# A change to a kernel

A Trainium2 kernel in raw Bass. Each change is traced through the code before it is run; then its result is given, and at the end why.

## The inputs

From the reference program:

~~~python
kernel_name = 'mk_perceiver_d1_seqx_r4_5c6122'
~~~

The reference program's inputs, by name, type and shape:

~~~text
x: float32 [8, 64, 256]
ctx_1024: float32 [8, 1601, 256]
L0_xattn_Wq: float32 [256, 256]
L0_xattn_bq: float32 [256]
L0_xattn_Wk: float32 [256, 256]
L0_xattn_bk: float32 [256]
L0_xattn_Wv: float32 [256, 256]
L0_xattn_bv: float32 [256]
L0_xattn_Wo: float32 [256, 256]
L0_xattn_bo: float32 [256]
L0_attn_key: float32 [4, 512, 256]
L0_attn_value: float32 [4, 512, 256]
L0_attn_in_proj_weight: float32 [768, 256]
L0_attn_out_proj_weight: float32 [256, 256]
L0_ffn_Wg: float32 [256, 8]
L0_ffn_bg: float32 [8]
L0_ffn_W1: float32 [8, 256, 1024]
L0_ffn_b1: float32 [8, 1024]
L0_ffn_W2: float32 [8, 1024, 256]
L0_ffn_b2: float32 [8, 256]
~~~

## The kernel

This version passes the check below. Parts that the changes do not touch are left out, as marked.

~~~python
from contextlib import ExitStack
import concourse.bass as bass
from concourse import mybir
F32 = mybir.dt.float32
F32R = mybir.dt.float32r
BF16 = mybir.dt.bfloat16
ACT = mybir.ActivationFunctionType
ALU = mybir.AluOpType
AX = mybir.AxisListType
P = 128
B, Q, D = 8, 64, 256
S = 1601
H, DK = 16, 16
DC = D // P
HG = P // DK
G = H // HG
PAIRS = HG // 2
TOK = B * Q
TT = TOK // P
KT = -(-S // P)
ROWS = [min(P, S - P * k) for k in range(KT)]
CW = 402
CH = [0, 400, 800, S - CW]
NC = len(CH)
EDGE = [0] + [c + CW for c in CH]
ROW_TILES = 2
RT = P // ROW_TILES
RH = HG // ROW_TILES
E, HID = 8, 1024
HC = HID // P
EPS = 1e-5
SCALE = 0.25
FAR = -1e30
STEPS = 2 * KT
CONST_DMAS, LATE_DMAS = 2, 7
CONSTS_MADE = 3
RING_BANKS = range(2, 7)
LATE_BANKS = range(4, 7)
SUM_PIECES = 4
K_UNITS = G * NC
PIECES = 4
PIECE = DC * HID // PIECES
K_AT = {k: [k] for k in range(K_UNITS)}
V_AT = {3: [0, 1]} | {k: [k - 2] for k in range(4, KT)}
def in_order(counts):
    return {k: range(sum(n for j, n in counts.items() if j < k), sum(n for j, n in counts.items() if j <= k))
            for k in counts}
M_PAIRS = K_UNITS * PAIRS // ROW_TILES
M_AT = in_order({1: 2, 2: 2, 3: 2, 4: 1, 5: 2, 6: 2, 7: 1, 8: 2, 9: 2})
SPLIT_AT = {2: (1, 3), 6: (2, 0), 8: (2, 1), 11: (2, 2)}
FIRST_ORDER = [
# ... lines 52 to 57 left out
    [("M", 8), ("M", 9), ("K", 6), ("V", 3)],
    [("M", 10), ("M", 11), ("K", 7), ("V", 4)],
    [("M", 12), ("M", 13), ("V", 5), ("V", 6), ("M", 14), ("M", 15)],
    [("V", 7), ("V", 8), ("V", 9), ("X", 0), ("X", 1), ("V", 10)],
]
FIRST_STEPS = len(FIRST_ORDER)
FIRST_SPLIT = {1: [(0, 1)], 2: [(0, 2)], 4: [(0, 3)], 9: [(1, 0)]}
FIRST_V_SPLIT_AT = 2
SPLIT_BY_POOL = [(0, 2), (0, 3)]
WARM_UP = (6, 12)
FIRST_TILE_SPLIT = {0: (1, 1), 1: (1, 2)}
REST_STATS_AT = 0
REST_CHAIN = {3: ["p1"], 5: ["r1"], 6: ["p2"], 8: ["r2"], 9: ["p3"], 11: ["r3"]}
SHIFT_AT = KT - 1
FIND_SHIFT_AT = KT - 3
OWN_V = {0: 11, 1: 12}
LAST_V_AT = 1
CHAIN_AT = {3: ["y1"], 5: ["xt1"], 6: ["qk", "v"], 8: ["s0"], 10: ["st00", "st01"], 12: ["s1"], 13: ["st10", "st11"],
            15: ["o0"], 16: ["o1"], 18: ["y2"], 20: ["xt2"], 21: ["router"], 24: ["gt"], 25: ["b2"]}
CHAIN_AT_LAST = {2: ["y1"], 4: ["xt1"], 5: ["qk", "v"], 7: ["s0"], 8: ["st00", "st01"], 10: ["s1"],
                 11: ["st10", "st11"], 12: ["o0", "o1"], 14: ["y2"], 16: ["xt2"], 17: ["router"], 19: ["gt"],
                 20: ["b2"]}
CHAIN_ALONE = {1: ["y1"], 2: ["xt1"], 3: ["qk"], 5: ["s0", "s1", "v"], 6: ["st00", "st01"], 7: ["st10", "st11"],
               8: ["o0", "o1"], 9: ["y2"], 11: ["xt2"], 12: ["router"], 15: ["gt"], 16: ["b2"]}
ALONE_BANKS = [6, 2, 7, 3]
DONE_TILES = TT - 1
FIRST_HIDDEN = {0: [0, 1], 1: [2], 3: [3, 4], 9: [5, 6], 11: [7]}
FIRST_SPLIT_H = {0: [0, 1], 2: [2], 6: [3], 7: [4], 10: [5], 11: [6], 12: [7]}
FIRST_OUTPUT = {1: [0], 2: [1], 8: [2, 3, 4], 11: [5], 12: [6, 7]}
SECOND_HI_AT, SECOND_LO_AT = 4, 7
EXP_FROM, EXP_TO = 5, (7, 12)
LAST_ROWS_AT = 13
SPLIT_W_AT = [5, 6, 7, 8, 9, 10, 11, 12]
def both_tiles(pairs):
    return [("M", ROW_TILES * u + r) for u in pairs for r in range(ROW_TILES)]
READ_BY_ACT = {"p1", "p2", "p3", "v", "V", "VL", "X", "xt1", "qk", "st00", "st01", "st10", "st11", "xt2", "router", "gt"}
class Units:
    def __init__(self, before, batch_after, chain, own=True, after_shift=len(V_AT[SHIFT_AT]), banks=RING_BANKS,
                 late_banks=None):
        chain = chain or {}
        self.chain = chain
        self.after_shift = after_shift
        self.before = before
        self.at = {}
# ... lines 102 to 112 left out
        self.bank = [late_banks[n % len(late_banks)] if late_banks and n >= self.early else banks[n % len(banks)]
                     for n in range(len(order))]
    def counts(self, n):
        a = sum(self.by_act[:n])
        return n, a, n - a
    def bank_of(self, n):
        return self.bank[n]
    def total(self):
        return self.counts(len(self.by_act))
    def wait_filled(self, eng, sem, n):
        eng.wait_ge(sem, self.before[0] + n + 1)
    def wait_read_act(self, eng, by_act, kind):
        n = next(n for s in range(STEPS) for n, k, _ in self.at[s] if k == kind)
        eng.wait_ge(by_act, self.before[1] + self.counts(n + 1)[1])
    def wait_shift(self, eng, by_act, bi):
        if bi == 0:
            eng.wait_ge(by_act, self.before[1] - self.after_shift)
        else:
            n = max(n for s in range(KT) for n, kind, _ in self.at[s] if kind == "X")
            eng.wait_ge(by_act, self.before[1] + self.counts(n + 1)[1])
    def wait_keys(self, eng, by_dve, bi):
        if bi == 0:
            eng.wait_ge(by_dve, self.before[2])
        else:
            n = max(n for s in range(KT) for n, kind, _ in self.at[s] if kind == "K")
            eng.wait_ge(by_dve, self.before[2] + self.counts(n + 1)[2])
    def wait_free(self, eng, by_act, by_dve, n):
        same = [m for m in range(n) if self.bank[m] == self.bank[n]]
        if not same:
            if n == 0 and not (isinstance(self.before[1], int) and self.before[1] == 0):
                eng.wait_ge(by_act, self.before[1])
                eng.wait_ge(by_dve, self.before[2])
            return
        a, d = self.counts(same[-1] + 1)[1:]
        if self.by_act[same[-1]]:
            eng.wait_ge(by_act, self.before[1] + a)
        else:
            eng.wait_ge(by_dve, self.before[2] + d)
    def wait_early(self, eng, by_act, by_dve):
        a, d = self.counts(self.early)[1:]
        eng.wait_ge(by_act, self.before[1] + a)
        eng.wait_ge(by_dve, self.before[2] + d)
def alternate(a, b):
    row = []
    while a or b:
        row += a[:1] + b[:1]
        a, b = a[1:], b[1:]
    return row
def step_units(k, own, following, chain):
    m = both_tiles(M_AT.get(k, [])) if following else []
    if following and k == SHIFT_AT:
        m = [("X", g) for g in range(G)]
    others = [("K", u) for u in K_AT.get(k, [])] if following else []
    others += [(c, 0) for c in chain]
    row = m + others
    ahead = len(m[:ROW_TILES])
    row += [("VL", OWN_V[k])] if own and k in OWN_V else []
    row += [("V", u) for u in V_AT.get(k, [])] if following else []
    return ahead, row
def unit_of_max(u):
    c, rest = divmod(u, G * PAIRS)
    g, rest = divmod(rest, PAIRS)
    i, r = divmod(rest, ROW_TILES)
    width = EDGE[c + 1] - EDGE[c]
    return c, g, r * (PAIRS // ROW_TILES) + i, width + width % 2
def add(a, b, times=1):
    return tuple(x + times * y for x, y in zip(a, b))
def runs():
# ... lines 181 to 183 left out
        row = [u for kind, n in units for u in (both_tiles([n]) if kind == "M" else [(kind, n)])]
        prologue.at[s] = [(len(order) + i, *r) for i, r in enumerate(row)]
        order += [kind for kind, _ in row]
    prologue.by_act = [k in READ_BY_ACT for k in order]
    prologue.bank = [RING_BANKS[n % len(RING_BANKS)] for n in range(len(order))]
    first = Units(prologue.total(), 2, REST_CHAIN, after_shift=1)
    start = add(first.before, first.total())
    middle_total = Units(start, 2, CHAIN_AT).total()
    def middle(t):
        return Units(add(start, middle_total, t - 1), 2, CHAIN_AT)
    last = Units(add(start, middle_total, TT - 2), 1, CHAIN_AT_LAST, late_banks=LATE_BANKS)
    tail = Units(add(last.before, last.total()), 0, CHAIN_ALONE, False, banks=ALONE_BANKS)
    return prologue, first, middle, last, tail
PROLOGUE, FIRST, MIDDLE, LAST, TAIL = runs()
def perceiver_kernel(nc, x, ctx_t, w_t, wg_t, biases, bo_row, bg_row, w1, b1, w2, b2, eye, masks, causal, out):
    stack = ExitStack()
    with stack:
        def sem(name):
            return stack.enter_context(nc.semaphore(name))
        def sb(name, shape, dt=F32, where=stack):
            return where.enter_context(nc.sbuf_tensor(name, shape, dt))
# ... lines 205 to 207 left out
        ones_f = sb("ones_f", [P, P])
# ... lines 209 to 216 left out
        bo_all = sb("bo_all", [1, D])
# ... lines 218 to 221 left out
        x_all = sb("x_all", [P, TT, D])
# ... lines 223 to 225 left out
        w_sb = sb("w_sb", [P, 6, DC, D])
        causal_sb = sb("causal_sb", [P, Q])
        causal_bf = sb("causal_bf", [P, Q], BF16)
        o_t = sb("o_t", [P, G, P])
# ... lines 230 to 253 left out
        earlier = sb("earlier", [P, E, E])
# ... lines 255 to 295 left out
        bank = stack.enter_context(nc.psum_tensor("bank", [P, 8, 512], F32))
        O = 7
# ... lines 298 to 310 left out
        xn_ready = sem("xn_ready")
# ... lines 312 to 325 left out
        read_dve = sem("read_dve")
# ... lines 327 to 345 left out
        tile_done = sem("tile_done")
        w_in = [sem(f"w_in{i}") for i in range(2)]
        w_hi_done = sem("w_hi_done")
        w_split = sem("w_split")
        h_psum = sem("h_psum")
        h_ready = sem("h_ready")
        h_split = sem("h_split")
        y_chunk = sem("y_chunk")
        y_taken = sem("y_taken")
        stored = sem("stored")
        block = stack.enter_context(nc.Block())
        def chunk_of_all(e, c):
            return (e + 1) * HC + c
        def score_bank(b, k):
            return ROW_TILES * (k % 2) if isinstance(b, int) and b == B - 1 else 0
        def is_first(b):
            return isinstance(b, int) and b == 0
        def split_lo(engine, eng, b, c):
            eng.wait_ge(ctx_hi_done, b * NC + c + 1)
            engine.tensor_tensor(ctx_lo[:, :, EDGE[c]:EDGE[c + 1]], ctx_raw[:, c % 2, :, 0:EDGE[c + 1] - EDGE[c]],
                                 ctx_hi[:, :, EDGE[c]:EDGE[c + 1]].bitcast(F32),
                                 ALU.subtract).then_inc(ctx_lo_done, 1)
# ... lines 368 to 381 left out
        def _(sp):
            sp.dma_start(x_all[:, 0:1, :], x[:, 0:1, :]).then_inc(x_in, 16)
            def load(b, c):
                if not (is_first(b) and c < 2):
                    sp.wait_ge(ctx_lo_done, b * NC + c - 1)
                sp.dma_start(ctx_raw[:, c % 2, :, 0:EDGE[c + 1] - EDGE[c]],
                             ctx_t[b, :, :, EDGE[c]:EDGE[c + 1]]).then_inc(ctx_in[c % 2], 16)
            def load_expert(e, i):
                sp.dma_start(raw_sb[i][:, 0], w1[e]).then_inc(w_in[i], 16)
                sp.dma_start(raw_sb[i][:, 1], w2[e]).then_inc(w_in[i], 16)
            sp.dma_start(ident[:, :], eye).then_inc(consts_in, 16)
            sp.dma_start(bias_sb[:, :, :], biases).then_inc(consts_in, 16)
            load(0, 0)
            sp.dma_start(w_raw[:, 0], w_t[:, 6]).then_inc(k_weights_in, 16)
            sp.dma_start(w_sb[:, 0], w_t[:, 0]).then_inc(weights_in, 16)
            load(0, 1)
            sp.dma_start(w_raw[:, 1], w_t[:, 7]).then_inc(v_weights_in, 16)
            for dst, src in ((bo_sb[:, :], bo_row), (bg_sb[:, :], bg_row), (wg_sb[:, :, :], wg_t),
                             (b1_sb[:, :, :], b1), (b2_sb[:, :], b2), (causal_sb[:, :], causal)):
                sp.dma_start(dst, src).then_inc(late_in, 16)
            load(0, 2)
            sp.dma_start(x_all[:, 1:TT, :], x[:, 1:TT, :]).then_inc(rest_in, 16)
            load(0, 3)
            sp.dma_start(w_sb[:, 1:6], w_t[:, 1:6]).then_inc(late_in, 16)
            for c in range(NC):
                load(1, c)
            with sp.Fori(1, TT) as t:
                for bi in range(2):
                    for c in range(NC):
                        load(2 * t + bi, c)
            sp.wait_ge(scores_done, (B - 1) * KT + LAST_V_AT + 2)
            load_expert(0, 0)
            load_expert(1, 1)
            with sp.Fori(1, E // 2) as p:
                for i in range(2):
                    sp.wait_ge(w_split, (2 * p + i - 1) * 2 * PIECES)
                    load_expert(2 * p + i, i)
            sp.wait_ge(y_taken, E)
            sp.dma_start(out, x_all[:, :, :]).then_inc(stored, 16)
            sp.wait_ge(stored, 16)
        @block.gpsimd
        def _(pool):
            nc.gpsimd.memset(zero[:, :], 0.0).then_inc(consts_made, 1)
            nc.gpsimd.memset(neg_half[:, :], -0.5).then_inc(exponent_made, 1)
            nc.gpsimd.memset(ones_bf[:, :], 1.0).then_inc(consts_made, 1)
            nc.gpsimd.memset(ones_f[:, :], 1.0).then_inc(consts_made, 1)
            pool.dma_start(mask_sb[:, :], masks).then_inc(mask_in, 16)
            pool.wait_ge(exponent_made, 1)
            def inverse_root(n, first=0, width=1):
                pool.wait_ge(stats_ready, n)
                at = slice(first, first + width)
                nc.gpsimd.tensor_tensor(rstd[:, at], var_eps[:, at], neg_half[:, at],
                                        ALU.pow).then_inc(rstd_ready, 1)
            inverse_root(1)
            pool.wait_ge(weights_hi_done, 2)
            pool.wait_ge(kv_weights_split, 1)
            nc.gpsimd.tensor_tensor(wv_lo[:, :, :], w_raw[:, 1], wv_hi[:, :, :].bitcast(F32),
                                    ALU.subtract).then_inc(kv_weights_split, 1)
            for b, c in SPLIT_BY_POOL:
                pool.wait_ge(ctx_lo_done, b * NC + c)
                split_lo(nc.gpsimd, pool, b, c)
            pool.wait_ge(consts_made, CONSTS_MADE)
            pool.wait_ge(rstd_ready, 1)
            def tile(t, more, chain):
                for s in range(STEPS):
                    bi, k = divmod(s, KT)
                    b = 2 * t + bi
                    if not more == bi == 1:
                        sum_probabilities(nc.gpsimd, pool, b, k, s, SUM_PIECES)
                    if t == 0 and s == REST_STATS_AT:
                        inverse_root(2, 1, TT - 1)
                    if "y1" in chain.get(s, []):
                        inverse_root(2 * t + 1)
                    if "y2" in chain.get(s, []):
                        inverse_root(2 * t + 2)
            tile(0, 2, {})
            for t in range(1, TT - 1):
                tile(t, 2, CHAIN_AT)
            tile(TT - 1, 1, CHAIN_AT_LAST)
            inverse_root(2 * TT + 1)
            inverse_root(2 * TT + 2)
        @block.scalar
        def _(act):
            def split_hi(b, c):
                act.wait_ge(ctx_in[c % 2], 16 * (2 * b + c // 2 + 1))
                nc.scalar.activation(ctx_hi[:, :, EDGE[c]:EDGE[c + 1]], ctx_raw[:, c % 2, :, 0:EDGE[c + 1] - EDGE[c]],
                                     ACT.Copy).then_inc(ctx_hi_done, 1)
            def queries_hi(src, t):
                for g in range(G):
                    nc.scalar.activation(q_hi[:, 2 * t:2 * t + 2, g, :],
                                         src[:, g * P:g * P + P].rearrange("p (b q) -> p b q", b=2),
                                         ACT.Identity, bias=bias_sb[:, 0, g:g + 1]).then_inc(q_hi_done, 1)
            def unit(units, n, kind, u, t, b, parity):
                if kind[0] == "r" and kind != "router":
                    units.wait_filled(act, filled, n)
                    queries_hi(bank[:, units.bank_of(n), :], int(kind[1]))
                    return
                if kind == "M" or kind in ("y1", "s0", "s1", "o0", "o1", "y2", "b2"):
                    return
                src = bank[:, units.bank_of(n), :]
                units.wait_filled(act, filled, n)
                if kind == "K":
                    c, g = divmod(u, G)
                    nc.scalar.activation(k_hi[parity][:, g, EDGE[c]:EDGE[c + 1]], src[:, EDGE[c] - CH[c]:CW],
                                         ACT.Identity, bias=bias_sb[:, 1, g:g + 1]).then_inc(k_hi_done, 1)
                elif kind in ("V", "VL"):
                    nc.scalar.activation(v_sb[0:ROWS[u], u * D:u * D + D], src[0:ROWS[u], 0:D],
                                         ACT.Copy).then_inc(read_act, 1)
                elif kind == "X":
                    nc.scalar.activation(shift_rows[:, parity, u, :], src, ACT.Copy,
                                         scale=1.0 / RT).then_inc(read_act, 1)
                elif kind == "xt1" or kind[0] == "p":
                    nc.scalar.activation(xn_t[:, :, :].rearrange("p c n -> p (c n)"), src[:, 0:D],
                                         ACT.Copy).then_inc(read_act, 1)
                elif kind == "qk":
                    nc.scalar.activation(k2_t[:, :, :], src[:, G * P:2 * G * P].rearrange("p (g n) -> p g n", g=G),
                                         ACT.Copy)
                    nc.scalar.activation(q2_t[:, :, :], src[:, 0:G * P].rearrange("p (g n) -> p g n", g=G),
                                         ACT.Copy, scale=SCALE).then_inc(read_act, 1)
                elif kind == "v":
                    nc.scalar.activation(v2[:, :], src[:, 0:D], ACT.Copy).then_inc(read_act, 1)
                elif kind.startswith("st"):
                    bi, g = int(kind[2]), int(kind[3])
                    rows = slice(bi * Q, bi * Q + Q)
                    nc.scalar.activation(probs2[rows, g * 512:g * 512 + 512], src[rows, :], ACT.Exp)\
                        .then_inc(read_act, 1)
                elif kind == "xt2":
                    nc.scalar.activation(xn_t[:, :, :].rearrange("p c n -> p (c n)"), src[:, 0:D],
                                         ACT.Copy).then_inc(read_act, 1)
                    act.wait_ge(read_act, units.before[1] + units.counts(n + 1)[1])
                    nc.scalar.activation(xn2_hi[:, :, bass.ds(t * P, P)], xn_t[:, :, :], ACT.Copy)\
                        .then_inc(xn2_hi_done, 1)
                elif kind == "router":
                    act.wait_ge(negmax_ready, t + 1)
                    nc.scalar.activation(logits[:, :], src[:, 0:E], ACT.Exp, bias=row_max[:, :],
                                         accum_out=row_sum[:, :]).then_inc(read_act, 1)
                elif kind == "gt":
                    nc.scalar.activation(gates_t[:, :], src[0:E, 0:P], ACT.Copy).then_inc(read_act, 1)
            def step(units, s, t, b, parity):
                for n, kind, u in units.at[s]:
                    if not (kind == "X" and units is not PROLOGUE):
                        unit(units, n, kind, u, t, b, parity)
            def prepare(k):
                for b, c in FIRST_SPLIT.get(k, []):
                    split_hi(b, c)
                if k == FIRST_V_SPLIT_AT:
                    act.wait_ge(v_weights_in, 16)
                    weights_hi(1, wv_hi)
                step(PROLOGUE, k, 0, 0, 0)
            def weights_hi(w, dst):
                nc.scalar.activation(dst[:, :, :], w_raw[:, w], ACT.Copy).then_inc(weights_hi_done, 1)
# ... lines 533 to 546 left out
            def split_w(i, count, j):
                w, part = divmod(j, PIECES)
                if j == 0:
                    act.wait_ge(w_in[i], count)
                at = slice(part * PIECE, part * PIECE + PIECE)
                nc.scalar.activation(w_hi[i][:, w, at], raw_sb[i][:, w, at], ACT.Copy).then_inc(w_hi_done, 1)
            def gelu(e, c, n, at, width, wait):
                act.wait_ge(h_psum, n + 1)
                if wait:
                    act.wait_ge(h_split, n - 1)
                nc.scalar.activation(h_raw[:, c % 2, 0:width], bank[:, at, 0:width],
                                     ACT.Gelu, bias=b1_sb[:, bass.ds(e, 1), c:c + 1].rearrange("p a b -> p (a b)"))\
                    .then_inc(h_ready, 1)
# ... lines 560 to 586 left out
            def alone(s):
                for m, kind, u in TAIL.at[s]:
                    unit(TAIL, m, kind, u, TT - 1, B, 0)
            def use_table(function):
                nc.scalar.activation(warm[:, :], zero[:, :], function)
# ... lines 592 to 603 left out
            def last_rows():
                for c in range(HC):
                    alone(LAST_ROWS_AT + c)
                    gelu(0, c, chunk_of_all(0, c), c % 3, P, True)
                    if c < PIECES:
                        split_w(1, 32, PIECES + c)
            def experts(p, more):
                for i in range(2):
                    e = 2 * p + i
                    if is_first(e):
                        last_rows()
                        continue
                    for c in range(HC):
                        if is_first(p) and c < 2:
                            alone(LAST_ROWS_AT + HC + c)
                        gelu(e, c, chunk_of_all(e, c), c % 4, TOK, True)
                        if i == 0 or more:
                            if c == PIECES:
                                act.wait_ge(y_chunk, chunk_of_all(e, 0))
                            split_w((i + 1) % 2, 32 * (p + 1 + i), c)
            experts(0, True)
# ... lines 625 to 628 left out
        def _(dve):
            links = [0, 0]
            def link(ins):
                links[0] += 1
                ins.then_inc(dve_step, 1)
                dve.wait_ge(dve_step, links[1] + links[0])
            def statistics(src, at=0):
                link(nc.vector.bn_stats(stats[:, at, :], src))
                nc.vector.memset(unused[:, :], 0.0)
                link(nc.vector.bn_aggr(mean_var[:, at, :], stats[:, at, :]))
            def normalize(dst, src, n, done, at=0):
                dve.wait_ge(rstd_ready, n)
                nc.vector.tensor_scalar(dst, src, mean_var[:, at, 0:1], rstd[:, at:at + 1], ALU.subtract,
                                        ALU.mult).then_inc(done, 1)
            def own_heads(src, read, count):
                both = src.rearrange("p (w s q) -> p w s q", w=2 * G, s=2)
                link(nc.vector.tensor_scalar(odd, both[:, :, 1, :], mask_sb[:, HG + 1:HG + 2], None, ALU.mult))
                nc.vector.scalar_tensor_tensor(out=own, in0=both[:, :, 0, :], scalar=mask_sb[:, HG:HG + 1],
                                               in1=odd, op0=ALU.mult, op1=ALU.add).then_inc(read, 1)
                dve.wait_ge(read, count)
            def divide_heads(dst, done):
                link(nc.vector.reciprocal(own[:, G:2 * G, :], own[:, G:2 * G, :]))
                nc.vector.tensor_tensor(dst, own[:, 0:G, :], own[:, G:2 * G, :], ALU.mult).then_inc(done, 1)
            def on_diagonal(dst, values, done):
                nc.vector.tensor_tensor(dst, ident[:, :].unsqueeze(1).broadcast_to([P, G * PAIRS, P]),
                                        values.unsqueeze(2).broadcast_to([P, G * PAIRS, P]), ALU.mult).then_inc(done, 1)
            def spread_own_queries(bi, dst):
                nc.vector.tensor_tensor(
                    dst[:, :, :, :], q2_t[:, :, bi * Q:bi * Q + Q].unsqueeze(2).broadcast_to([P, G, HG, Q]),
                    mask_sb[:, 0:HG].unsqueeze(1).unsqueeze(3).broadcast_to([P, G, HG, Q]),
                    ALU.mult).then_inc(qbd2_ready, 1)
            def spread_queries(b, parity, which=None):
                mask = row_mask[:, :].unsqueeze(1).unsqueeze(3).broadcast_to([P, G, RH, Q])
                for part, dst, done in ((q_hi, qbd_hi, qbd_hi_ready), (q_lo, qbd_lo, qbd_ready)):
                    if which and dst is not which:
                        continue
                    values = part[:, bass.ds(b, 1)].rearrange("p b g q -> p (b g) q").bitcast(F32)
                    nc.vector.tensor_tensor(dst[:, parity], values.unsqueeze(2).broadcast_to([P, G, RH, Q]),
                                            mask, ALU.mult).then_inc(done, 1)
            def queries_lo(src, t, done):
                dve.wait_ge(q_hi_done, G * t + G)
                for g in range(G):
                    nc.vector.scalar_tensor_tensor(
                        out=q_lo[:, 2 * t:2 * t + 2, g, :], in0=src[:, g * P:g * P + P].rearrange("p (b q) -> p b q", b=2),
                        scalar=bias_sb[:, 0, g:g + 1], in1=q_hi[:, 2 * t:2 * t + 2, g, :].bitcast(F32), op0=ALU.add,
                        op1=ALU.subtract).then_inc(q_split if g < G - 1 else done, 1)
            def unit(units, n, kind, u, t, b, parity):
                src = bank[:, units.bank_of(n), :]
                if kind[0] == "r" and kind != "router":
                    queries_lo(src, int(kind[1]), read_dve)
                    return
                if kind == "K":
                    c, g = divmod(u, G)
                    dve.wait_ge(k_hi_done, b * K_UNITS + u + 1)
                    nc.vector.scalar_tensor_tensor(
                        out=k_lo[parity][:, g, EDGE[c]:EDGE[c + 1]], in0=src[:, EDGE[c] - CH[c]:CW],
                        scalar=bias_sb[:, 1, g:g + 1], in1=k_hi[parity][:, g, EDGE[c]:EDGE[c + 1]].bitcast(F32),
                        op0=ALU.add, op1=ALU.subtract).then_inc(read_dve, 1)
                elif kind == "router":
                    units.wait_filled(dve, filled, n)
                    nc.vector.tensor_reduce(row_max[:, :], src[:, 0:E], AX.X, ALU.max, negate=True)\
                        .then_inc(negmax_ready, 1)
                elif kind == "xt2":
                    dve.wait_ge(xn2_hi_done, t + 1)
                    nc.vector.tensor_tensor(xn2_lo[:, :, bass.ds(t * P, P)], xn_t[:, :, :],
                                            xn2_hi[:, :, bass.ds(t * P, P)].bitcast(F32), ALU.subtract)\
                        .then_inc(xn2_split, 1)
                if kind in READ_BY_ACT or kind == "K":
                    return
                units.wait_filled(dve, filled, n)
                if kind == "M":
                    c, g, j, width = unit_of_max(u)
                    nc.vector.tensor_reduce(maxes[:, g * PAIRS + j, c:c + 1], src[:, 0:width], AX.X,
                                            ALU.max).then_inc(read_dve, 1)
                elif kind in ("y1", "y2"):
                    x_tile = x_all[:, bass.ds(t, 1), :].rearrange("p a n -> p (a n)")
                    nc.vector.tensor_tensor(x1[:, :], src[:, 0:D], x_tile if kind == "y1" else x1[:, :],
                                            ALU.add).then_inc(read_dve, 1)
                elif kind in ("s0", "s1"):
                    nc.vector.tensor_tensor(masked[:, :, :], src.rearrange("p (n k) -> p n k", k=Q),
                                            causal_sb[:, :].unsqueeze(1).broadcast_to([P, G * PAIRS, Q]),
                                            ALU.add).then_inc(read_dve, 1)
                elif kind in ("o0", "o1"):
                    bi = int(kind[1])
                    own_heads(src, read_dve, units.before[2] + units.counts(n + 1)[2])
                    divide_heads(o2_t[:, :, bi * Q:bi * Q + Q], o2_ready)
                elif kind == "b2":
                    x_tile = x_all[:, bass.ds(t, 1), :].rearrange("p a n -> p (a n)")
                    nc.vector.tensor_tensor(x_tile, x1[:, :], src[:, 0:D], ALU.add).then_inc(read_dve, 1)
                    nc.vector.memset(unused[:, :], 0.0).then_inc(tile_done, 1)
            def after_units(units, s, *kinds):
                for n, kind, _ in units.at[s]:
                    if kinds and kind not in kinds:
                        continue
                    if kind in ("y1", "y2", "s0", "s1"):
                        dve.wait_ge(read_dve, units.before[2] + units.counts(n + 1)[2])
                    if kind in ("y1", "y2"):
                        statistics(x1[:, :])
                        nc.vector.tensor_scalar(var_eps[:, 0:1], mean_var[:, 0, 1:2], EPS, None,
                                                ALU.add).then_inc(stats_ready, 1)
                    elif kind in ("s0", "s1"):
                        link(nc.vector.tensor_reduce(neg_max2[:, :], masked[:, :, :], AX.X, ALU.max, negate=True))
# ... lines 731 to 747 left out
            def chain_between(units, s, t):
# ... lines 749 to 761 left out
                if "router" in before:
                    route(units, t)
            def variances(first, last):
                for t in range(first, last):
                    statistics(x_all[:, t, :], t)
                nc.vector.tensor_scalar(var_eps[:, first:last], mean_var[:, first:last, 1], EPS, None,
                                        ALU.add).then_inc(stats_ready, 1)
            dve.wait_ge(x_in, 16)
            variances(0, 1)
            normalize(xn[:, :], x_all[:, 0, :], 1, xn_ready)
            def find_shift():
                link(nc.vector.tensor_reduce(neg_max[:, :], maxes[:, :, :], AX.X, ALU.max, negate=True))
                on_diagonal(shift[:, :, :], neg_max[:, :], shift_ready)
            def prepare(k):
                if k == FIRST_STEPS - 1:
                    dve.wait_ge(read_dve, PROLOGUE.total()[2])
                    find_shift()
                    queries_lo(bank[:, 1, :], 0, q_split)
                    dve.wait_ge(q_split, G)
                    spread_queries(0, 0, qbd_lo)
                for b, c in FIRST_SPLIT.get(k, []):
                    if (b, c) not in SPLIT_BY_POOL:
                        split_lo(nc.vector, dve, b, c)
                for n, kind, u in PROLOGUE.at[k]:
                    unit(PROLOGUE, n, kind, u, 0, 0, 0)
# ... lines 787 to 805 left out
            def split_w(i, n, j):
                w, part = divmod(j, PIECES)
                at = slice(part * PIECE, part * PIECE + PIECE)
                dve.wait_ge(w_hi_done, n + 1)
                nc.vector.tensor_tensor(w_lo[i][:, w, at], raw_sb[i][:, w, at], w_hi[i][:, w, at].bitcast(F32),
                                        ALU.subtract).then_inc(w_split, 1)
            last_rest = max(n for s in range(KT) for n, kind, _ in FIRST.at[s] if kind[0] == "r")
            rest_queries_read = FIRST.before[2] + FIRST.counts(last_rest + 1)[2]
            def tile(t, units, more, chain):
                for s in range(STEPS):
# ... lines 816 to 819 left out
                    if k == 0 and more > bi:
                        if not is_first(b):
                            dve.wait_ge(scores_done, b * KT)
                            dve.wait_ge(q_split, G + TT - 1)
                            dve.wait_ge(read_dve, rest_queries_read)
                        spread_queries(b + 1, (bi + 1) % 2)
                    if k == 1 and not is_first(b):
# ... lines 827 to 829 left out
                    if k == FIND_SHIFT_AT and more > bi:
                        n = max(n for j in range(s) for n, kind, _ in units.at[j] if kind == "M")
                        dve.wait_ge(read_dve, units.before[2] + units.counts(n + 1)[2])
                        find_shift()
                    for m, kind, u in units.at[s]:
# ... lines 835 to 862 left out
            divide_heads(o_t[:, :, Q:2 * Q], o_ready)
            def gated_sum(e, first, last, at):
                for t in range(first, last):
                    ins = nc.vector.scalar_tensor_tensor(
                        out=x_all[:, t, :], in0=bank[:, at + t // 2, (t % 2) * D:(t % 2) * D + D],
                        scalar=gates[:, t, bass.ds(e, 1)], in1=x_all[:, t, :], op0=ALU.mult, op1=ALU.add)
                ins.then_inc(y_taken, 1)
            def split_h(c, n, width, wait):
                dve.wait_ge(h_ready, n + 1)
                if wait:
                    dve.wait_ge(y_chunk, n - 3)
                link(nc.vector.tensor_copy(h_hi[:, c % 4, 0:width], h_raw[:, c % 2, 0:width]))
                nc.vector.tensor_tensor(h_lo[:, c % 4, 0:width], h_raw[:, c % 2, 0:width],
                                        h_hi[:, c % 4, 0:width].bitcast(F32), ALU.subtract).then_inc(h_split, 1)
            def alone(s):
                for m, kind, u in TAIL.at[s]:
                    unit(TAIL, m, kind, u, TT - 1, B, 0)
                    if kind == "s0":
                        after_units(TAIL, s, "s0")
                after_units(TAIL, s, "y1", "y2", "s1")
                chain_between(TAIL, s, TT - 1)
# ... lines 884 to 890 left out
            def last_rows():
                for c in range(HC):
                    alone(LAST_ROWS_AT + c)
                    split_h(c, chunk_of_all(0, c), P, True)
                    if c < PIECES:
                        split_w(1, 3 * PIECES + c, PIECES + c)
            def experts(p, more):
                for i in range(2):
                    e = 2 * p + i
                    if is_first(e):
                        last_rows()
                        continue
                    for c in range(HC):
                        if is_first(p) and c < 2:
                            alone(LAST_ROWS_AT + HC + c)
                        split_h(c, chunk_of_all(e, c), TOK, True)
                        if i == 0 or more:
                            split_w((i + 1) % 2, (e + 1) * 2 * PIECES + c, c)
                        if c == 2:
                            dve.wait_ge(y_chunk, chunk_of_all(e, 0))
                            gated_sum(e - 1, 0, TT, 4 + 2 * ((i + 1) % 2))
            experts(0, True)
            start = links[0]
            per = 2 * HC
            with dve.Fori(1, E // 2 - 1) as p:
                links[0] = start
                links[1] = (p - 1) * per
                experts(p, True)
            links[:] = [start + (E // 2 - 2) * per, 0]
            experts(E // 2 - 1, False)
            dve.wait_ge(y_chunk, chunk_of_all(E, 0))
            gated_sum(E - 1, 0, TT, 6)
        @block.tensor
        def _(pe):
            def split_product(dst, pairs, start=True, stop=True, **more):
                n = 0
                for (a_hi, a_lo), (b_hi, b_lo) in pairs:
                    for lhs, rhs in ((a_hi, b_hi), (a_hi, b_lo), (a_lo, b_hi)):
                        n += 1
                        last = nc.tensor.matmul(dst, lhs, rhs, start=(start and n == 1),
                                                stop=(stop and n == 3 * len(pairs)), **more)
                return last
            def weigh_heads(dst_bank, at, lhs, p_rows, start, stop, place):
                for g in range(G):
                    for j in range(PAIRS):
                        m = place(g, j)
                        ins = nc.tensor.matmul(dst_bank[32 * j:32 * j + 32, (at + g) * P:(at + g + 1) * P], lhs(g, j),
                                               p_rows[:, m * P:(m + 1) * P],
                                               start=(start and g == 0), stop=stop, skip_group_check=True)
                return ins
            def by_group(g, j):
                return g * PAIRS + j
            def by_row_tile(g, j):
                r, i = divmod(j, PAIRS // ROW_TILES)
                return (r * G + g) * (PAIRS // ROW_TILES) + i
            def transposes(dst):
                for c in range(DC):
                    ins = nc.tensor.transpose(dst[:, c * P:c * P + P], xn[:, c * P:c * P + P], ident[:, :])
                return ins
            def own_queries_of(dst):
                for g in range(G):
                    for c in range(DC):
                        ins = nc.tensor.matmul(dst[:, g * P:g * P + P], w_sb[:, 0, c, g * P:g * P + P], xn_t[:, c, :],
                                               start=(c == 0), stop=(c == DC - 1))
                return ins
            def unit(units, n, kind, u, t, b, parity):
                dst = bank[:, units.bank_of(n), :]
                units.wait_free(pe, read_act, read_dve, n)
                if kind == "K":
                    c, g = divmod(u, G)
# ... lines 961 to 979 left out
                elif kind == "M":
# ... lines 981 to 984 left out
                        pe.wait_ge(qbd_hi_ready, b + 1)
                    rows = slice(RT * r, RT * r + RT)
                    ins = nc.tensor.matmul(dst[:, 0:width],
                                           qbd_hi[rows, parity, g, 2 * i:2 * i + 2, :].rearrange("p s q -> p (s q)"),
                                           k_hi[parity][rows, g, EDGE[c + 1] - width:EDGE[c + 1]],
                                           start=True, stop=True)
                elif kind == "y1":
                    pe.wait_ge(o_ready, 2 * t + 2)
                    for g in range(G):
                        nc.tensor.matmul(dst[:, 0:D], o_t[:, g, :], w_sb[:, 1, g, :], start=(g == 0), stop=False)
                    ins = nc.tensor.matmul(dst[:, 0:D], ones_f[0:1, :], bo_all[:, :], start=False, stop=True)
                elif kind[0] == "p":
                    pe.wait_ge(xn_ready, int(kind[1]) + 1)
                    ins = transposes(dst)
                elif kind[0] == "r" and kind != "router":
                    units.wait_read_act(pe, read_act, f"p{kind[1]}")
                    ins = own_queries_of(dst)
                elif kind == "xt1":
                    pe.wait_ge(xn1_ready, t + 1)
                    ins = transposes(dst)
# ... lines 1005 to 1068 left out
            def scores(units, b, bi, k):
                n = b * KT + k
                rows = ROWS[k]
                if units is LAST and bi == 1 and k >= 1:
                    if k == 1:
                        units.wait_early(pe, read_act, read_dve)
                    pe.wait_ge(exp_done, n - 1)
                elif not (is_first(b) and k == 0):
                    pe.wait_ge(exp_done, n)
                if k == 0:
                    pe.wait_ge(qbd_ready, b + 1)
                    units.wait_shift(pe, read_act, bi)
                    units.wait_keys(pe, read_dve, bi)
                keys = slice(k * P, k * P + rows)
                for g in range(G):
# ... lines 1084 to 1095 left out
            def weigh(b, bi, k):
                n = b * KT + k
                buf = (KT * bi + k) % 2
                pe.wait_ge(exp_done, n + 1)
                if k == 0 and not is_first(b):
                    pe.wait_ge(o_read, b)
                rows = slice(0, ROWS[k])
                weigh_heads(bank[:, O, :], 0, lambda g, j: v_sb[rows, k * D + g * P + 32 * j:k * D + g * P + 32 * j + 32],
                            probs[rows, buf, :], k == 0, k == KT - 1, by_row_tile).then_inc(pv_done, 1)
            def denominators(b):
                pe.wait_ge(summed, (b + 1) * KT)
                weigh_heads(bank[:, O, :], G, lambda g, j: ones_f[:, 0:32], prob_sum[:, :], False, True,
                            by_row_tile).then_inc(denom_done, 1)
            def prepare(k):
                for n, kind, u in PROLOGUE.at[k]:
                    unit(PROLOGUE, n, kind, u, 0, 0, 0)
            def warm_up(count):
                for _ in range(count):
                    nc.tensor.matmul(bank[:, O, :], ones_bf[:, :], ones_bf[:, :].unsqueeze(1).broadcast_to([P, 4, P]),
                                     start=True, stop=True)
            pe.wait_ge(consts_made, CONSTS_MADE)
            warm_up(WARM_UP[0])
            pe.wait_ge(consts_in, CONST_DMAS * 16)
            pe.wait_ge(xn_ready, 1)
            transposes(bank[:, 0, :]).then_inc(xt_psum, 1)
            warm_up(WARM_UP[1])
# ... lines 1122 to 1154 left out
            tile(TT - 1, LAST)
            weigh(B - 1, 1, KT - 1)
            denominators(B - 1)
            def hidden(i, c, at, first, last):
                w = [part[i][:, 0, :].rearrange("p (d n) -> p d n", d=DC) for part in (w_hi, w_lo)]
                cols, toks = slice(c * P, c * P + P), slice(first * P, last * P)
                split_product(bank[:, at, 0:(last - first) * P],
                              [((w[0][:, d, cols], w[1][:, d, cols]), (xn2_hi[:, d, toks], xn2_lo[:, d, toks]))
                               for d in range(DC)]).then_inc(h_psum, 1)
            def output(i, c, n, at, first, last):
                pe.wait_ge(h_split, n + 1)
                cols = slice(c * D, c * D + D)
                for t in range(first, last):
                    toks = slice((t - first) * P, (t - first) * P + P)
                    ins = split_product(bank[:, at + t // 2, (t % 2) * D:(t % 2) * D + D],
                                        [((h_hi[:, c % 4, toks], h_lo[:, c % 4, toks]),
                                          (w_hi[i][:, 1, cols], w_lo[i][:, 1, cols]))],
                                        start=(c == 0 and (t % 2 == 0 or t == first)), stop=(c == HC - 1), skip_group_check=True)
                ins.then_inc(y_chunk, 1)
            def alone(s):
                for n, kind, u in TAIL.at[s]:
                    unit(TAIL, n, kind, u, TT - 1, B, 0)
            for s in range(LAST_ROWS_AT):
                alone(s)
                for c in FIRST_HIDDEN.get(s, []):
                    if c == 0:
                        pe.wait_ge(w_split, PIECES)
                        pe.wait_ge(xn2_split, DONE_TILES)
# ... lines 1183 to 1189 left out
            def last_rows():
                pe.wait_ge(xn2_split, TT)
                for c in range(HC):
                    n = chunk_of_all(0, c)
                    alone(LAST_ROWS_AT + c)
                    pe.wait_ge(h_ready, n - 1 if c < 2 else n - 2)
                    hidden(0, c, c % 3, DONE_TILES, TT)
                    if c >= 2:
                        output(0, c - 2, n - 2, 4, DONE_TILES, TT)
            def experts(p):
                for i in range(2):
                    e = 2 * p + i
                    if is_first(e):
                        last_rows()
                        continue
                    second = is_first(p)
                    for c in range(HC):
                        n = chunk_of_all(e, c)
                        if c == 0:
                            pe.wait_ge(w_split, e * 2 * PIECES + PIECES)
                        if c == 2 and second:
                            pe.wait_ge(tile_done, TT)
                        if second and c < 2:
                            alone(LAST_ROWS_AT + HC + c)
                        pe.wait_ge(h_ready, n - 1 if second and c < 2 else n - 3)
                        hidden(i, c, c % 4, 0, TT)
                        if c >= 2:
                            if c == 2:
                                pe.wait_ge(w_split, e * 2 * PIECES + 2 * PIECES)
                            if c == 2 and not second:
                                pe.wait_ge(y_taken, e - 1)
                            output(i, c - 2, n - 2, 4 + 2 * i, 0, TT)
                        else:
                            output((i + 1) % 2, HC + c - 2, n - 2, 4 + 2 * ((i + 1) % 2),
                                   DONE_TILES if second else 0, TT)
            experts(0)
            with pe.Fori(1, E // 2) as p:
                experts(p)
            for c in (HC - 2, HC - 1):
                output(1, c, chunk_of_all(E - 1, c), 6, 0, TT)
def kernel(**a):
    import numpy as np
    import concourse.bacc as bacc
    from concourse.bass_utils import run_bass_kernel_spmd
    def t(w):
        w = np.asarray(w)
        return w.T.reshape(DC, P, -1).transpose(1, 0, 2)
    f = {k: np.asarray(v) for k, v in a.items()}
    wi = f["L0_attn_in_proj_weight"]
    ctx = f["ctx_1024"].transpose(0, 2, 1).reshape(B, DC, P, S).transpose(0, 2, 1, 3)
    weights = np.stack([t(f["L0_xattn_Wq"]), t(f["L0_xattn_Wo"]), t(wi[0:D]), t(wi[D:2 * D]), t(wi[2 * D:3 * D]),
                        t(f["L0_attn_out_proj_weight"]), t(f["L0_xattn_Wk"]), t(f["L0_xattn_Wv"])], 1)
    biases = np.stack([f["L0_xattn_" + n].reshape(DC, P).T for n in ("bq", "bk", "bv")], 1)
    row = np.arange(P)
    head = (row[:, None] // DK == np.arange(HG)[None]).astype(np.float32)
    parity = (row[:, None] // DK % 2 == np.arange(2)[None]).astype(np.float32)
    hidden = np.where(np.arange(Q)[None] > (row % Q)[:, None], np.float32(FAR), np.float32(0))
    arrays = {
        "x": f["x"].reshape(TT, P, D).transpose(1, 0, 2),
        "ctx_t": ctx, "w_t": weights, "wg_t": t(f["L0_ffn_Wg"].T), "biases": biases,
        "bo_row": f["L0_xattn_bo"][None], "bg_row": f["L0_ffn_bg"][None],
        "w1": f["L0_ffn_W1"].reshape(E, DC, P, HID).transpose(0, 2, 1, 3),
        "b1": f["L0_ffn_b1"].reshape(E, HC, P).transpose(2, 0, 1),
        "w2": f["L0_ffn_W2"].reshape(E, HC, P, D).transpose(0, 2, 1, 3),
        "b2": f["L0_ffn_b2"],
        "eye": np.eye(P, dtype=np.float32), "masks": np.concatenate([head, parity], 1), "causal": hidden,
    }
    nc = bacc.Bacc("TRN2", target_bir_lowering=False, num_devices=1)
    args, feeds = [], {}
    for name, v in arrays.items():
        v = np.ascontiguousarray(v)
        feeds["in_" + name] = v
        args.append(nc.dram_tensor("in_" + name, v.shape, mybir.dt.from_np(v.dtype), kind="ExternalInput").ap())
    out = nc.dram_tensor("result", (P, TT, D), F32, kind="ExternalOutput").ap()
    perceiver_kernel(nc, *args, out)
    r = run_bass_kernel_spmd(nc, [feeds], core_ids=[0])
    return r.results[0]["result"].transpose(1, 0, 2).reshape(B, Q, D)
~~~

## The check

Each version is built for the chip and then run in the instruction-level simulator with its race detector on. The run must end, and the outputs must be finite and agree with the reference within bounds. A version can fail by a data race, a semaphore race, a deadlock, NaN or inf, wrong values, a read of memory that it has not written, or a refusal by the build. The simulator fills memory that was never written with NaN and refuses most reads of bytes that still belong to an earlier tile.

## Change 1, to the kernel above

~~~diff
--- before.py
+++ after.py
@@ -64,10 +64,10 @@
 FIRST_SPLIT = {1: [(0, 1)], 2: [(0, 2)], 4: [(0, 3)], 9: [(1, 0)]}
 FIRST_V_SPLIT_AT = 2
 SPLIT_BY_POOL = [(0, 2), (0, 3)]
-WARM_UP = (6, 12)
+WARM_UP = (6, 8)
 FIRST_TILE_SPLIT = {0: (1, 1), 1: (1, 2)}
 REST_STATS_AT = 0
-REST_CHAIN = {3: ["p1"], 5: ["r1"], 6: ["p2"], 8: ["r2"], 9: ["p3"], 11: ["r3"]}
+REST_CHAIN = {3: ["p1"], 5: ["r1"], 6: ["p2"], 8: ["r2"], 9: ["p3"], 11: ["r3"], 13: ["bias"]}
 SHIFT_AT = KT - 1
 FIND_SHIFT_AT = KT - 3
 OWN_V = {0: 11, 1: 12}
@@ -352,6 +352,7 @@
         h_split = sem("h_split")
         y_chunk = sem("y_chunk")
         y_taken = sem("y_taken")
+        y_tile = sem("y_tile")
         stored = sem("stored")
         block = stack.enter_context(nc.Block())
         def chunk_of_all(e, c):
@@ -416,9 +417,10 @@
                 for i in range(2):
                     sp.wait_ge(w_split, (2 * p + i - 1) * 2 * PIECES)
                     load_expert(2 * p + i, i)
-            sp.wait_ge(y_taken, E)
-            sp.dma_start(out, x_all[:, :, :]).then_inc(stored, 16)
-            sp.wait_ge(stored, 16)
+            for t in range(TT):
+                sp.wait_ge(y_taken, E + t)
+                sp.dma_start(out[:, t:t + 1, :], x_all[:, t:t + 1, :]).then_inc(stored, 16)
+            sp.wait_ge(stored, 16 * TT)
         @block.gpsimd
         def _(pool):
             nc.gpsimd.memset(zero[:, :], 0.0).then_inc(consts_made, 1)
@@ -476,7 +478,7 @@
                     units.wait_filled(act, filled, n)
                     queries_hi(bank[:, units.bank_of(n), :], int(kind[1]))
                     return
-                if kind == "M" or kind in ("y1", "s0", "s1", "o0", "o1", "y2", "b2"):
+                if kind in ("M", "bias", "y1", "s0", "s1", "o0", "o1", "y2", "b2"):
                     return
                 src = bank[:, units.bank_of(n), :]
                 units.wait_filled(act, filled, n)
@@ -672,6 +674,8 @@
                         out=q_lo[:, 2 * t:2 * t + 2, g, :], in0=src[:, g * P:g * P + P].rearrange("p (b q) -> p b q", b=2),
                         scalar=bias_sb[:, 0, g:g + 1], in1=q_hi[:, 2 * t:2 * t + 2, g, :].bitcast(F32), op0=ALU.add,
                         op1=ALU.subtract).then_inc(q_split if g < G - 1 else done, 1)
+            bias_added = FIRST.before[2] + FIRST.counts(1 + next(n for s in range(STEPS) for n, kind, _ in FIRST.at[s]
+                                                                 if kind == "bias"))[2]
             def unit(units, n, kind, u, t, b, parity):
                 src = bank[:, units.bank_of(n), :]
                 if kind[0] == "r" and kind != "router":
@@ -700,7 +704,14 @@
                     c, g, j, width = unit_of_max(u)
                     nc.vector.tensor_reduce(maxes[:, g * PAIRS + j, c:c + 1], src[:, 0:width], AX.X,
                                             ALU.max).then_inc(read_dve, 1)
+                elif kind == "bias":
+                    dve.wait_ge(xn_ready, TT)
+                    nc.vector.tensor_tensor(x_all[:, :, :], x_all[:, :, :],
+                                            src[:, 0:D].unsqueeze(1).broadcast_to([P, TT, D]), ALU.add)\
+                        .then_inc(read_dve, 1)
                 elif kind in ("y1", "y2"):
+                    if kind == "y1":
+                        dve.wait_ge(read_dve, bias_added)
                     x_tile = x_all[:, bass.ds(t, 1), :].rearrange("p a n -> p (a n)")
                     nc.vector.tensor_tensor(x1[:, :], src[:, 0:D], x_tile if kind == "y1" else x1[:, :],
                                             ALU.add).then_inc(read_dve, 1)
@@ -918,8 +929,9 @@
                 experts(p, True)
             links[:] = [start + (E // 2 - 2) * per, 0]
             experts(E // 2 - 1, False)
-            dve.wait_ge(y_chunk, chunk_of_all(E, 0))
-            gated_sum(E - 1, 0, TT, 6)
+            for t in range(TT):
+                dve.wait_ge(y_tile, t + 1)
+                gated_sum(E - 1, t, t + 1, 6)
         @block.tensor
         def _(pe):
             def split_product(dst, pairs, start=True, stop=True, **more):
@@ -991,8 +1003,10 @@
                 elif kind == "y1":
                     pe.wait_ge(o_ready, 2 * t + 2)
                     for g in range(G):
-                        nc.tensor.matmul(dst[:, 0:D], o_t[:, g, :], w_sb[:, 1, g, :], start=(g == 0), stop=False)
-                    ins = nc.tensor.matmul(dst[:, 0:D], ones_f[0:1, :], bo_all[:, :], start=False, stop=True)
+                        ins = nc.tensor.matmul(dst[:, 0:D], o_t[:, g, :], w_sb[:, 1, g, :], start=(g == 0),
+                                               stop=(g == G - 1))
+                elif kind == "bias":
+                    ins = nc.tensor.matmul(dst[:, 0:D], ones_f[0:1, :], bo_all[:, :], start=True, stop=True)
                 elif kind[0] == "p":
                     pe.wait_ge(xn_ready, int(kind[1]) + 1)
                     ins = transposes(dst)
@@ -1161,7 +1175,7 @@
                 split_product(bank[:, at, 0:(last - first) * P],
                               [((w[0][:, d, cols], w[1][:, d, cols]), (xn2_hi[:, d, toks], xn2_lo[:, d, toks]))
                                for d in range(DC)]).then_inc(h_psum, 1)
-            def output(i, c, n, at, first, last):
+            def output(i, c, n, at, first, last, by_tile=False):
                 pe.wait_ge(h_split, n + 1)
                 cols = slice(c * D, c * D + D)
                 for t in range(first, last):
@@ -1170,7 +1184,10 @@
                                         [((h_hi[:, c % 4, toks], h_lo[:, c % 4, toks]),
                                           (w_hi[i][:, 1, cols], w_lo[i][:, 1, cols]))],
                                         start=(c == 0 and (t % 2 == 0 or t == first)), stop=(c == HC - 1), skip_group_check=True)
-                ins.then_inc(y_chunk, 1)
+                    if by_tile:
+                        ins.then_inc(y_tile, 1)
+                if not by_tile:
+                    ins.then_inc(y_chunk, 1)
             def alone(s):
                 for n, kind, u in TAIL.at[s]:
                     unit(TAIL, n, kind, u, TT - 1, B, 0)
@@ -1226,7 +1243,7 @@
             with pe.Fori(1, E // 2) as p:
                 experts(p)
             for c in (HC - 2, HC - 1):
-                output(1, c, chunk_of_all(E - 1, c), 6, 0, TT)
+                output(1, c, chunk_of_all(E - 1, c), 6, 0, TT, c == HC - 1)
 def kernel(**a):
     import numpy as np
     import concourse.bacc as bacc
~~~

### Trace

1. The diff, hunk by hunk.
 - `WARM_UP` goes from (6, 12) to (6, 8): fewer warm-up matmuls into bank O = 7. `REST_CHAIN` gains `13: ["bias"]`, one more unit in FIRST, in a ring bank from 2 to 6.
 - A new semaphore `y_tile`.
 - SP: the single store of `out` becomes TT = 4 stores, each after `y_taken >= E + t`, with a final wait on `stored` of 64.
 - ACT: `unit` returns at once for "bias".
 - DVE: a constant `bias_added`; a "bias" branch that adds a PSUM row block to `x_all`; a `read_dve` wait before "y1".
 - DVE end: four waits on `y_tile`, each followed by a `gated_sum` of one tile at bank base 6.
 - PE: "y1" loses its bias matmul; a "bias" branch multiplies `ones_f[0:1, :]` by `bo_all`.
 - PE: `output` gains `by_tile`, used only for the last chunk, c = 7 of expert 7.

2. Warm-up. Eight instead of twelve matmuls go to bank 7 with `start=True, stop=True`. PE queues them after `transposes(bank[:, 0, :])`. No semaphore counts them, and a later `weigh` with k == 0 starts bank 7 afresh. This closes.

3. Bookkeeping of the "bias" unit. KT = 13, so step 13 is bi = 1, k = 0 of FIRST. "bias" is not in `READ_BY_ACT`, so the unit belongs to DVE's count, and its branch gives exactly one `read_dve` increment. `start = add(first.before, first.total())` carries the extra unit into every later run. The string begins with "b", so the tests `kind[0] == "r"` and `kind[0] == "p"` do not catch it; the printed DVE branches before it do not either. ACT returns before `wait_filled`. `Units.__init__`, `runs` and `tile` are partly left out, so the placement of units is taken as they do it for the other chain entries.

4. Banks after the shift. The bank is `banks[n % len(banks)]` over five ring banks, so the two units of an M pair at n and n + 1 still get different banks. `wait_free` takes the last earlier unit of the same bank and waits for its reader, and unit 0 of a run waits for all of the previous run. One more unit cannot leave a bank with an unwaited reader.

5. Can the DVE add touch `x_all` too early? Readers of the original x are the statistics and `normalize`, both on DVE. The branch does `dve.wait_ge(xn_ready, TT)`. PE's p3 waits `xn_ready >= 3 + 1` at step 9, so the fourth normalization has to be issued before then, and the count of 4 is reachable at step 13. A normalization that has finished has read its tile, and its mean came from statistics chained by `link`. The operands are two inputs, of which only `src` is PSUM; the VectorE rule of at most one PSUM tensor input holds. The shapes are [128, 4, 256] against a broadcast of [128, 256].

6. The reader of the biased x is "y1": `dve.wait_ge(read_dve, bias_added)`. `bias_added` is `FIRST.before[2]` plus the DVE count through the bias unit, the same form as `rest_queries_read`. The first "y1" comes in the next run, so this wait is always met. Each token row gets `bo_all` once: added to x, removed from the y1 matmul. The y1 accumulation now ends with `stop=(g == G - 1)`, g = 1, and begins with `start=(g == 0)`. Values agree up to rounding.

7. Who writes `bo_all` before PE reads it at step 13? The only printed lines are its allocation and the two matmuls. Its writer lies in lines that are left out. The old read stood behind `o_ready >= 2 * t + 2`, which came later than step 13; the new branch has no wait beyond `wait_free`. This remains an open exposure, and the verdict does not rest on it.

8. `y_taken` and the store. In-loop `gated_sum` calls run for e - 1 = 0 to 6, giving 7 increments. The four new calls give 8, 9, 10 and 11. SP waits for 8, 9, 10, 11, in tile order, all from one engine. PE's `y_taken >= e - 1` needs at most 6. Each store reads tile t while DVE may write tile t + 1, disjoint bytes. `stored` is waited for only at its full total of 64, so mixed increments from the four DMAs do no harm.

9. `y_chunk` loses its last increment. The removed wait was for `chunk_of_all(E, 0)` = 9 * 8 = 72. The other waits are `n - 3`, at most 71 - 3 = 68, and `chunk_of_all(e, 0)`, at most 64. No wait needs 72 any more, so no hang follows. `y_tile` rises to 4 and is waited for at 1, 2, 3, 4.

10. The last chunk on PE: `bank[:, at + t // 2, (t % 2) * D:...]` with at = 6. Tiles 0 and 1 share bank 6, at columns 0:256 and 256:512. Tiles 2 and 3 share bank 7 the same way. Each tile is three matmuls writing all 128 partitions. With `by_tile`, the third matmul of tile 0 raises `y_tile` to 1, and PE goes straight on to tile 1 in bank 6 with no wait between.
 DVE passes `dve.wait_ge(y_tile, 1)` and runs `gated_sum(E - 1, 0, 1, 6)`, reading `bank[:, 6, 0:256]`. Is anything ordering that read against PE's writes to `bank[:, 6, 256:512]`? PE waits only once per `output`, on `h_split`, before the loop. DVE's wait covers tile 0 alone. So nothing does.

11. Does disjointness of columns rescue it? The Trainium skill, on PSUM, says that a TensorE write and a VectorE read in the same bank and the same 32-partition quadrant collide even at disjoint columns, that the hardware neither stalls nor arbitrates, and that guarding is by bank and quadrant. Both accesses span all four quadrants. The removed line `dve.wait_ge(y_chunk, chunk_of_all(E, 0))` was what kept the read behind every tile.

12. The remaining trips. At t = 1, DVE reads bank 6 while PE writes tile 2 in bank 7: different banks, no conflict. At t = 2, DVE reads bank 7 columns 0:256 while PE may write tile 3 at columns 256:512, the same conflict. At t = 3, PE has finished. The data columns themselves never overlap, so a byte-level view sees no fault; the fault is at bank level.

13. Weighing. Counts, semaphores, the store and the arithmetic hold. The strongest finding is the unordered PE write and DVE read in banks 6 and 7 at t = 0 and t = 2, which falls under a PSUM bank conflict. Second, only possible, is the earlier read of `bo_all`, whose ordering is not printed. The forecast is a data race through the bank conflict; the main chance of a pass is that the check tracks PSUM by bytes only.

Verdict before the run: it fails with a data race (chance of passing: 36 in 100).

### Result

The version failed with a data race.

~~~text
PsumBankConflict: PSUM bank conflict (core 0): DVE READ(bank) and the earlier PE WRITE(bank) both use PSUM bank 6, partitions 0-31, and nothing orders them: the earlier instruction is PE instruction #5415 and engine DVE is only synchronized with PE instructions through #5412.
Prior Instruction I-10096 :  PE Matmult out=[dt.float32@bank_set+3328:[[4096, 128], [1, 256]]] in=[dt.float32r@w_hi_1_set+3840:[[4096, 128], [1, 256]], dt.float32r@h_lo_set+1664:[[2048, 128], [1, 128]]] start_tensor_calc=False stop_tensor_calc=True tile_size=(128, 128) tile_position=(0, 0)  update:S[y_tile]++1
Current Instruction I-3969 : DVE TensorScalarPtr wait:S[y_tile]>=1 out=[dt.float32@x_all_set:[[1024, 128], [1, 256]]] in=[dt.float32@bank_set+3072:[[4096, 128], [1, 256]], dt.float32@gates_set+7:[[32, 128], [1, 1]], dt.float32@x_all_set:[[1024, 128], [1, 256]]] op0=AluOpType.mult reverse0=False op1=AluOpType.add reverse1=False apply_transpose=False is_tensor_scalar_addr=False is_scalar_tensor_tensor=True is_tensor_tensor_scan=False negate_second_output=False  update:S[y_taken]++1
~~~

## Trying a fix

Steps 10 to 12 found this: DVE's `y_tile` wait for 1 covers PE through #5412, while #5415, tile 1's last matmul, writes bank 6 from offset 3328 beside the read at 3072. Each wait must cover both tiles of its bank; bank 7 has the same slip at t = 2.

~~~diff
--- before.py
+++ after.py
@@ -931,5 +931,5 @@
             experts(E // 2 - 1, False)
             for t in range(TT):
-                dve.wait_ge(y_tile, t + 1)
+                dve.wait_ge(y_tile, t - t % 2 + 2)
                 gated_sum(E - 1, t, t + 1, 6)
         @block.tensor
~~~

The waits become 2, 2, 4 and 4, so both tiles of bank 6, then of bank 7, are written before either is read. PE raises `y_tile` to 4 without waiting on these sums, so no deadlock arises. The four `y_taken` increments and stores stay as they were. The remaining risk is a fault hidden behind the first, perhaps in the unprinted ordering of `bo_all`, though that read comes much earlier in the kernel than the reported conflict. Chance of passing: 91 in 100.

The patched version passed the check.

The pass confirms that a wait covering both tiles of a bank removes the reported conflict; the patched version was not run on a chip. The patch cures the fault with no more order than the bank rule needs. It gives up only the overlap of tile 0's sum with tile 1's matmuls, and of tile 2's with tile 3's; the four stores remain. Bank 7 was mended without its own failing run, so that part is not proven by itself.

## Why change 1 failed

The rule is from the Trainium skill's PSUM page: two engines may not access one bank and quadrant at once, even at disjoint columns. Before the change, `dve.wait_ge(y_chunk, chunk_of_all(E, 0))`, that is 72, kept these reads behind all four tiles. By that page a chip would be harmed if the accesses overlap: `PSUM_COLLISION`, with wrong data likely in the read (not run).

The trace in hindsight. The forecast was right. Step 10 decided it and holds; step 11 supplied the bank rule. The recounts hold: `y_taken` reaches 11, the largest `y_chunk` wait left in the form `n - 3` is 68, and `y_tile` reaches 4. Step 12's second conflict, in bank 7 at t = 2, was never reported by a run; the same repaired line orders it. Step 7's doubt over `bo_all` rested on left-out lines; the patched version keeps that read unchanged and passes, so the check found no fault there. Steps 3 and 4 leaned on the partly printed `Units`, which the patch leaves alone. The doubt in step 13, whether the check tracks PSUM by bytes only, is settled: it tracks banks.

To carry over. When a wait for a whole PSUM output is split into waits per tile, check how many tiles share a bank: accesses by two different engines among PE, DVE and ACT to the same bank and quadrant, reads included, must be ordered one way or the other, disjoint columns included.
